# A change to a kernel

A Trainium2 kernel in raw Bass. Each change is traced through the code before it is run; then its result is given, and at the end why.

## The inputs

The reference program's inputs, by name, type and shape:

~~~text
x: float32 [16, 128, 128]
ctx_1024: float32 [16, 77, 128]
mask_BxS2_bf1: bool [16, 77]
g_xattn: float32 [2]
g_ffn: float32 [2]
L0_xattn_Wq: float32 [128, 16, 64]
L0_xattn_Wk: float32 [128, 16, 64]
L0_xattn_Wv: float32 [128, 16, 64]
L0_xattn_Wo: float32 [16, 64, 128]
L0_ffn_gate_w: float32 [128, 8]
L0_ffn_c_fc: float32 [8, 128, 512]
L0_ffn_fc_bias: float32 [8, 1, 512]
L0_ffn_c_proj: float32 [8, 512, 128]
L0_ffn_proj_bias: float32 [8, 1, 128]
L1_xattn_Wq: float32 [128, 128]
L1_xattn_bq: float32 [128]
L1_xattn_Wk: float32 [128, 128]
L1_xattn_bk: float32 [128]
L1_xattn_Wv: float32 [128, 128]
L1_xattn_bv: float32 [128]
L1_xattn_Wo: float32 [128, 128]
L1_xattn_bo: float32 [128]
L1_ffn_gate_w: float32 [16, 128]
L1_ffn_Wg: float32 [16, 256, 128]
L1_ffn_Wu: float32 [16, 256, 128]
L1_ffn_Wd: float32 [16, 128, 256]
L1_ffn_Ws_g: float32 [256, 128]
L1_ffn_Ws_u: float32 [256, 128]
L1_ffn_Ws_d: float32 [128, 256]
~~~

## The kernel

This version passes the check below. Parts that the changes do not touch are left out, as marked.

~~~python
from contextlib import ExitStack
import numpy as np
import concourse.bass as bass
from concourse import mybir
ALU = mybir.AluOpType
ACT = mybir.ActivationFunctionType
AX = mybir.AxisListType.X
F32 = mybir.dt.float32
BF16 = mybir.dt.bfloat16
U32 = mybir.dt.uint32
U8 = mybir.dt.uint8
P = 128
NB = 16
TK = 77
NH = 16
GH = 4
NG = NH // GH
D0 = 64
D1 = P // NH
BANK = 512
E0 = 8
F0 = 512
CAP0 = int(1.25 * NB * P * 2 / E0)
ST0 = CAP0 // P
E1 = 16
F1 = 256
CAP1 = int(P * 2.0 / E1)
SLOTS1 = E1 * CAP1
TILES0 = E0 * ST0
KEY = 2 * NB * P
ROUND = 1.5 * 2.0 ** 30
MINUS = -10000.0
EPS = 1e-5
KM_CHUNKS = [(0, 6), (6, 5), (11, 5)]
STOP = 4
C_ID, C_TRI, C_HM, C_REV, C_IOTA, C_KEY, C_BLK, C_PI, C_MR, C_END = np.cumsum([0, P, P, NH, E0, P, E0 * ST0, 2 * NB, 1, 1])
def constants():
    c = np.zeros((P, C_END), np.float32)
    c[:, C_ID:C_TRI] = np.eye(P)
    c[:, C_TRI:C_HM] = np.triu(np.ones((P, P)), 1)
    c[np.arange(P), C_HM + np.arange(P) // D1] = 1.0
    c[:, C_REV:C_IOTA] = E0 - np.arange(E0)
    c[:, C_IOTA:C_KEY] = np.arange(P)
    c[:, C_KEY:C_BLK] = (P * np.arange(ST0)[None, :] - KEY * (E0 - np.arange(E0))[:, None]).ravel()
    c[:, C_BLK:C_PI] = 1 + np.arange(2 * NB)
    c[:, C_PI] = np.arange(P)
    c[0, C_MR], c[1, C_MR] = 9984.0, 16.0
    return c
def ge(eng, sem, value):
    if isinstance(value, int) and value <= 0:
        return
    eng.wait_ge(sem, value)
def sweep(eng, n, step):
    step(0, 0)
    step(1, 1)
    with eng.Fori(0, (n - 4) // 2) as i:
        step(i * 2 + 2, 0)
        step(i * 2 + 3, 1)
    step(n - 2, 0)
    step(n - 1, 1)
def is_last(b, n):
    return isinstance(b, int) and b == n - 1
def program(nc, x, ctxT, maskb, gates, consts, w0kq, w0v, w0o, gw0, fc0, fb0, pj0, pb0,
            w1q, w1k, w1v, w1o, b1q, b1k, b1v, b1o, gw1, wg1, wu1, wd1, wsg, wsu, wsd, out):
    xn_dram = nc.dram_tensor("normalised_rows", (NB * P, P), F32, kind="Internal").ap()
    y_dram = nc.dram_tensor("expert_results", (2 * NB * P, P), F32, kind="Internal").ap()
    with ExitStack() as stack:
        def sb(name, shape, dt=F32):
            return stack.enter_context(nc.sbuf_tensor(name, shape, dt))
        def sem(name):
            return stack.enter_context(nc.semaphore(name))
        bank = [stack.enter_context(nc.psum_tensor(f"bank{i}", [P, BANK], F32)) for i in range(8)]
        def part(big, start, shape):
            n = int(np.prod(shape))
            v = big[:, start:start + n]
            if len(shape) > 1:
                names = "abcd"[:len(shape)]
                v = v.rearrange(f"p ({' '.join(names)}) -> p {' '.join(names)}",
                                **{k: s for k, s in zip(names[1:], shape[1:])})
            return v, start + n
        xr = sb("xr", [P, NB, P])
# ... lines 82 to 85 left out
        gate_t = sb("gate_t", [P, 4])
# ... lines 87 to 94 left out
        big_a = sb("big_a", [P, NB * NH * TK])
        km = big_a[:, :].rearrange("p (b h t) -> p b h t", b=NB, h=NH)
        big_b = sb("big_b", [P, NB * NH * (D0 + 1)])
# ... lines 98 to 100 left out
        xs = sb("xs", [P, 2, P])
        xnT = sb("xnT", [P, 2, P])
# ... lines 103 to 105 left out
        pT = sb("pT", [P, 2, GH, P])
        rs = sb("rs", [P, 2, GH])
        on = sb("on", [P, 2, NH * D0])
# ... lines 109 to 115 left out
        after_attention1 = o
# ... lines 117 to 162 left out
        xn4T, o = part(big_a, o, (NB, P))
        hot1, o = part(big_a, o, (NB, E1, CAP1))
        o1 = 0
        sc1, o1 = part(big_a, o1, (NB, E1))
        sel1, o1 = part(big_a, o1, (NB, E1))
        pos1, o1 = part(big_a, o1, (NB, E1))
        w1t, o1 = part(big_a, o1, (NB, E1))
        o2 = 0
        xt1, o2 = part(big_b, o2, (E1, NB, CAP1))
        eo1, o2 = part(big_b, o2, (NB, E1, CAP1))
        ohs, o2 = part(big_b, o2, (2, SLOTS1))
        sT, o2 = part(big_b, o2, (2, P))
        sT2, o2 = part(big_b, o2, (2, P))
        g1, o2 = part(big_b, o2, (2, BANK))
        h1, o2 = part(big_b, o2, (2, BANK))
        wgu, o2 = part(big_b, o2, (2, 2, F1))
        wdd, o2 = part(big_b, o2, (2, F1 // P, P))
        ows, o2 = part(big_b, o2, (2, SLOTS1))
        owT, o2 = part(big_b, o2, (2, 2, P))
        eos, o2 = part(big_b, o2, (2, SLOTS1))
        eoT, o2 = part(big_b, o2, (2, 2, P))
        gs, o2 = part(big_b, o2, (2, F1))
        hs, o2 = part(big_b, o2, (2, F1))
        yo, o2 = part(big_b, o2, (2, P))
        assert o <= NB * NH * TK and o2 <= NB * NH * (D0 + 1)
        gw1s = sb("gw1s", [P, E1])
        mx1 = sb("mx1", [P, NB])
        sel1b = sb("sel1b", [P, NB, E1], BF16)
        top8 = sb("top8", [P, 2, 8])
        wss = sb("wss", [P, 3, F1])
        names = """x_in con_in gate_in ctx_in w0v_in w0o_in small_in pb_in mask_in w1_in
# ... lines 194 to 199 left out
            fe_even fe_odd xe_even xe_odd t_ps t_ready up_ps up_ready dn_ps y_ready x2_ready
            xn4_ready x4_ps x4_ready lg1_ps sc1_in sc1_exp sc1_ready st_ps st_sb sel_ready se_ps
            sel_rows pos_ps hot_ready xst_ready gt_ps gt_ready
            we_even we_odd gu_ps ge_ready h_ready eo_ps eo_ready
            ow_ready es_ready tt_ps tt_ready et_ready sgu_ps sg_ready sh_ready fin_ps y_out_ready out_even out_odd""".split()
        S = {n: sem(n) for n in names}
        def attention_sems(k):
            return {n: sem(f"a{k}_{n}") for n in
                    """xs_ready xt_ps xnT_ready q_ps qT_ready kb_ready sc_ready max_ready sub_ready exp_ready
                    pt_ps pT_ready po_ps rcp_ready on_ready ot_ps oT_ready wo_done x_ready""".split()}
# ... lines 210 to 214 left out
        def attention_pe(pe, L):
            s, dh, k1 = L["sem"], L["dh"], L["k"] == 1
            def turn_x(b, p):
                pe.wait_ge(s["xs_ready"], b + 1)
                ge(pe, s["qT_ready"] if k1 else s["xnT_ready"], b)
                pe.transpose(b_xt[:, 0:P], xs[:, p, :], ident).then_inc(s["xt_ps"], 1)
            def queries(b, p):
                pe.wait_ge(s["xnT_ready"], b + 1)
                pe.matmul(b_xt[:, 0:P], w1[:, 0, :], xnT[:, p, :], start=True, stop=True).then_inc(s["q_ps"], 1)
            def scores(b, g, p):
                u = b * NG + g
# ... lines 226 to 231 left out
                if k1:
                    pe.matmul(o, qT[:, p, :], kbd[:, p, GH * g:GH * g + GH, :], start=True, stop=False)
                    pe.matmul(o.rearrange("p (h t) -> p h t", h=GH), ones[:, :],
                              mrow[:, b:b + 1, :].broadcast_to([P, GH, TK]) if isinstance(b, int)
                              else mrow[:, bass.ds(b, 1), :].broadcast_to([P, GH, TK]),
                              start=False, stop=True).then_inc(s["sc_ready"], 1)
                else:
                    pe.matmul(o, xnT[:, p, :], km[:, b, GH * g:GH * g + GH, :],
                              start=True, stop=True).then_inc(s["sc_ready"], 1)
            def turn_p(b, g):
                u = b * NG + g
                pe.wait_ge(s["exp_ready"], u + 1)
                ge(pe, s["pT_ready"], u - 1)
                for h in range(GH):
                    last = pe.transpose(b_pt[g % 2][0:TK, P * h:P * h + P], pr[:, g % 2, h, :], ident)
                last.then_inc(s["pt_ps"], 1)
            def values(b, g):
                u = b * NG + g
                pe.wait_ge(s["pT_ready"], u + 1)
                ge(pe, s["on_ready"], u)
                for h in range(GH):
                    last = pe.matmul(b_po[:, h * (dh + 1):(h + 1) * (dh + 1)], pT[:, g % 2, h, :],
                                     L["v"][:, b, GH * g + h, :], start=True, stop=True)
                last.then_inc(s["po_ps"], 1)
            nhalf, chunks = L["nhalf"], L["chunks"]
            def turn_o(b, p, hf):
                n = b * nhalf + hf
                pe.wait_ge(s["on_ready"], b * NG + (hf + 1) * (NG // nhalf))
                ge(pe, s["oT_ready"], n)
                for c in range(chunks):
                    at = P * (hf * chunks + c)
                    last = pe.transpose(b_ot[:, P * c:P * c + P], on[:, p, at:at + P], ident)
                last.then_inc(s["ot_ps"], 1)
            def project(b, hf):
                n = b * nhalf + hf
                pe.wait_ge(s["oT_ready"], n + 1)
                if hf == 0:
                    ge(pe, s["x_ready"], b)
                for c in range(chunks):
                    last = pe.matmul(b_y[:, 0:P], oT[:, hf, P * c:P * c + P], L["wo"][:, hf * chunks + c, :],
                                     start=(hf == 0 and c == 0), stop=(hf == nhalf - 1 and c == chunks - 1))
                last.then_inc(s["wo_done"], 1)
# ... lines 274 to 309 left out
            def stage(b, p):
                ge(dve, s["xt_ps"], b - 1)
                nc.vector.tensor_scalar(xs[:, p, :], xr[:, b, :], mean[:, b:b + 1] if isinstance(b, int) else mean[:, bass.ds(b, 1)],
                                        rstd[:, b:b + 1] if isinstance(b, int) else rstd[:, bass.ds(b, 1)],
                                        ALU.subtract, ALU.mult).then_inc(s["xs_ready"], 1)
            def softmax_in(b, g):
                u = b * NG + g
                dve.wait_ge(s["sc_ready"], u + 1)
                ge(dve, s["sub_ready"], u - 1)
                sc = b_sc[g % 2][:, 0:GH * TK].rearrange("p (h t) -> p h t", h=GH)
                nc.vector.tensor_reduce(nmx[:, g % 2, :], sc, AX, ALU.max, negate=True).then_inc(s["max_ready"], 1)
                dve.wait_ge(s["max_ready"], u + 1)
                ge(dve, s["pt_ps"], u - 1)
                nc.vector.tensor_tensor(pr[:, g % 2, :, :], sc,
                                        nmx[:, g % 2, :].unsqueeze(2).broadcast_to([P, GH, TK]),
                                        ALU.add).then_inc(s["sub_ready"], 1)
            def normalise(b, g, p):
                u = b * NG + g
                dve.wait_ge(s["po_ps"], u + 1)
                ge(dve, s["on_ready"], u - 1)
                po = b_po[:, 0:GH * (dh + 1)].rearrange("p (h d) -> p h d", h=GH)
                nc.vector.reciprocal(rs[:, g % 2, :], po[:, :, dh]).then_inc(s["rcp_ready"], 1)
                dve.wait_ge(s["rcp_ready"], u + 1)
                if g == 0:
                    ge(dve, s["ot_ps"], (b - 1) * nhalf)
                o = on[:, p, GH * g * dh:GH * (g + 1) * dh].rearrange("p (h d) -> p h d", h=GH)
                nc.vector.tensor_tensor(o, po[:, :, 0:dh], rs[:, g % 2, :].unsqueeze(2).broadcast_to([P, GH, dh]),
                                        ALU.mult).then_inc(s["on_ready"], 1)
# ... lines 338 to 346 left out
                    nc.vector.tensor_tensor(xr[:, b, :], ytmp[:, :], xr[:, b, :], ALU.add).then_inc(s["x_ready"], 1)
# ... lines 348 to 350 left out
            def stats_of(b):
                dve.wait_ge(s["x_ready"], b + 1)
                nc.vector.bn_stats(st[:, b, :], xr[:, b, :]).then_inc(S["stats"], 1)
            base = chain[0]
            def chain_at(b):
                return b + (base + 1)
# ... lines 357 to 378 left out
            def x_out(b, p):
                act.wait_ge(s["xt_ps"], b + 1)
                if k1:
                    ge(act, s["q_ps"], b - 1)
                else:
                    ge(act, s["sc_ready"], (b - 1) * NG)
                nc.scalar.activation(xnT[:, p, :], b_xt[:, 0:P], ACT.Copy).then_inc(s["xnT_ready"], 1)
            def q_out(b, p):
                act.wait_ge(s["q_ps"], b + 1)
                ge(act, s["sc_ready"], (b - 1) * NG)
                nc.scalar.activation(qT[:, p, :], b_xt[:, 0:P], ACT.Identity, bias=bq1[:, :],
                                     scale=D1 ** -0.5).then_inc(s["qT_ready"], 1)
            def o_out(b, hf):
                n = b * nhalf + hf
                act.wait_ge(s["ot_ps"], n + 1)
                if nhalf == 2:
                    ge(act, s["wo_done"], n - 1)
                else:
                    ge(act, s["wo_done"], n)
                nc.scalar.activation(oT[:, hf, 0:P * chunks], b_ot[:, 0:P * chunks],
                                     ACT.Copy).then_inc(s["oT_ready"], 1)
# ... lines 400 to 427 left out
        def link(dve, ins):
            chain[0] += 1
            ins.then_inc(S["dve_chain"], 1)
            dve.wait_ge(S["dve_chain"], chain[0])
# ... lines 432 to 452 left out
        def layer_norm_root(act, n):
            act.wait_ge(S["ln_var"], n)
            nc.scalar.activation(lnw[:, 4, :], lnw[:, 3, :], ACT.Sqrt).then_inc(S["ln_std"], 1)
        block = stack.enter_context(nc.Block())
        @block.sync
        def _(sp):
# ... lines 459 to 463 left out
            def head(h, p):
                ge(sp, S["m_ps"], h - 1)
                src = w0kq[h] if isinstance(h, int) else w0kq[h]
                sp.dma_start(wkq[0:D0, p, :, :], src).then_inc(S["wkq_odd" if p else "wkq_even"], 16)
# ... lines 468 to 478 left out
            sp.dma_start(gw1s[:, :], gw1).then_inc(S["small_in"], 16)
            sp.dma_start(wss[:, 0, :], wsg).then_inc(S["small_in"], 16)
            sp.dma_start(wss[:, 1, :], wsu).then_inc(S["small_in"], 16)
            sp.dma_start(wss[:, 2, :].rearrange("p (c d) -> p c d", c=F1 // P),
                         wsd.rearrange("(c p) d -> p c d", p=P)).then_inc(S["small_in"], 16)
# ... lines 484 to 489 left out
                def expert(e, p):
                    ge(sp, S["dn_ps"], (e - 1) * 2)
                    sp.dma_start(fbr[:, p, :], fb0[e]).then_inc(S["fe_odd" if p else "fe_even"], 16)
                    sp.dma_start(fc[:, p, :], fc0[e]).then_inc(S["fe_odd" if p else "fe_even"], 16)
                    sp.dma_start(pj[:, p, :, :], pj0[e].rearrange("(c p) d -> p c d", p=P)).then_inc(S["fe_odd" if p else "fe_even"], 16)
# ... lines 495 to 500 left out
                                     y_dram.rearrange("(k b p) d -> k p b d", k=2, p=P)[k][:, 4 * q:4 * q + 4, :]
                                     ).then_inc(S[f"y_in{q}"], 16)
            if STOP >= 4:
                sp.wait_ge(S["x2_ready"], 2 * NB)
                def expert1(e, p):
                    ge(sp, S["eo_ps"], e - 1)
                    w = S["we_odd" if p else "we_even"]
                    sp.dma_start(wgu[:, p, 0, :], wg1[e]).then_inc(w, 16)
                    sp.dma_start(wgu[:, p, 1, :], wu1[e]).then_inc(w, 16)
                    sp.dma_start(wdd[:, p, :, :], wd1[e].rearrange("(c p) d -> p c d", p=P)).then_inc(w, 16)
                sweep(sp, E1, expert1)
                def put_out(b, p):
                    sp.wait_ge(S["y_out_ready"], b + 1)
                    sp.dma_start(out.rearrange("(b p) d -> b p d", p=P)[b], yo[:, p, :]).then_inc(S["out_odd" if p else "out_even"], 16)
                sweep(sp, NB, put_out)
                sp.wait_ge(S["out_even"], 16 * NB // 2)
                sp.wait_ge(S["out_odd"], 16 * NB // 2)
            else:
                if STOP == 1:
# ... lines 520 to 522 left out
                if STOP == 3:
                    sp.wait_ge(S["stats"], NB * 4)
                sp.dma_start(out.rearrange("(b p) d -> p b d", p=P), xr[:, :, :]).then_inc(S["out_even"], 16)
                sp.wait_ge(S["out_even"], 16)
        @block.gpsimd
        def _(pool):
            g = nc.gpsimd
            g.memset(wkq[:, :, :, :], 0.0).then_inc(S["pads_ready"], 1)
            g.memset(big_b[:, :], 0.0).then_inc(S["v0_ready"], 1)
            g.memset(pT[:, :, :, :], 0.0).then_inc(S["zero_ready"], 1)
            pool.wait_ge(S["v0_ready"], 1)
            pool.dma_start(y_dram.rearrange("(p k) d -> p (k d)", p=P), big_b[:, 0:2 * NB * P]).then_inc(S["zero_dram"], 16)
            g.memset(ones[:, :], 1.0).then_inc(S["zero_ready"], 1)
            pool.wait_ge(S["zero_dram"], 16)
            g.memset(v0[:, :, :, D0:D0 + 1], 1.0).then_inc(S["v0_ready"], 1)
            if STOP >= 2:
                pool.wait_ge(layers[0]["sem"]["sc_ready"], NB * NG)
                g.memset(v1[:, :, :, :], 0.0).then_inc(S["pool_chain"], 1)
                pool.wait_ge(S["pool_chain"], 1)
                g.memset(v1[:, :, :, D1:D1 + 1], 1.0).then_inc(S["pool_chain"], 1)
                pool.wait_ge(S["key_ready"], 1)
                g.tensor_tensor(in_tile[:, 1, :, :], in_tile[:, 0, :, :],
                                con[:, C_BLK:C_PI].unsqueeze(2).broadcast_to([P, 2 * NB, TILES0]),
                                ALU.mult).then_inc(S["hi_ready"], 1)
                def rows_in(e):
                    if e >= 2:
                        pool.wait_ge(S["t_ps"], e - 1)
                    for t in range(ST0):
                        n = e * ST0 + t
                        pool.indirect_dma_start(xe[:, e % 2, t, :], None, xn_dram,
                                                bass.IndirectOffsetOnAxis(ap=idx_get[:, n:n + 1], axis=0),
                                                bounds_check=NB * P - 1, oob_is_err=False
                                                ).then_inc(S["xe_odd" if e % 2 else "xe_even"], 16)
                def results_out(e):
                    pool.wait_ge(S["y_ready"], e * 2 + 2)
                    for t in range(ST0):
                        n = e * ST0 + t
                        pool.indirect_dma_start(y_dram, bass.IndirectOffsetOnAxis(ap=idx_put[:, n:n + 1], axis=0),
                                                ye[:, e % 2, t, :], None, bounds_check=2 * NB * P - 1,
                                                oob_is_err=False).then_inc(S["put_odd" if e % 2 else "put_even"], 16)
                pool.wait_ge(S["rows_out"], 16 * NB // 4)
                pool.wait_ge(S["get_ready"], 1)
                for e in range(3):
                    rows_in(e)
                pool.wait_ge(S["put_ready"], 1)
                for e in range(E0):
                    results_out(e)
                    if e + 3 < E0:
                        rows_in(e + 3)
            if STOP >= 3:
                s = layers[1]["sem"]
                pool.wait_ge(S["k1_ready"], 1)
                def keys(b, p):
                    ge(pool, s["sc_ready"], (b - 1) * NG)
                    kb = kT1[:, b:b + 1, :] if isinstance(b, int) else kT1[:, bass.ds(b, 1), :]
                    g.tensor_tensor(kbd[:, p, :, :], kb.broadcast_to([P, NH, TK]),
                                    con[:, C_HM:C_REV].unsqueeze(2).broadcast_to([P, NH, TK]),
                                    ALU.mult).then_inc(s["kb_ready"], 1)
                sweep(pool, NB, keys)
            if STOP >= 4:
                pool.wait_ge(S["xn4_ready"], NB)
                def rows(b, p):
                    ge(pool, S["gt_ps"], b - 1)
                    g.tensor_copy(xs[:, p, :], xn4[:, b, :]).then_inc(S["xst_ready"], 1)
                sweep(pool, NB, rows)
                pool.wait_ge(S["eo_ready"], E1)
                def results(b, p):
                    ge(pool, S["tt_ps"], b - 1)
                    g.tensor_copy(eos[:, p, :], eo1[:, b, :, :].rearrange("p e c -> p (e c)")).then_inc(S["es_ready"], 1)
                sweep(pool, NB, results)
        @block.scalar
        def _(act):
            a = nc.scalar
            layer_norm_root(act, 1)
            act.wait_ge(S["gate_in"], 16)
            a.activation(gate_t[:, :], gate_raw[:, :], ACT.Tanh).then_inc(S["gate_ready"], 1)
            def m_out(h, p):
                act.wait_ge(S["m_ps"], h + 1)
                ge(act, S["km_ps"], (h - 1) * 3)
                a.activation(m_sb[:, p, :], bank[p][:, 0:P], ACT.Copy).then_inc(S["m_ready"], 1)
            m_out(0, 0)
            def head(h, p):
                if not is_last(h, NH):
                    m_out(h + 1, 1 - p)
            sweep(act, NH, head)
            act.wait_ge(S["v0_ready"], 2)
            for b in range(NB):
                act.wait_ge(S["v_ps"], 2 * b + 2)
                a.activation(v0[0:TK, b, 8:16, 0:D0], bank[(2 * b + 1) % 8][0:TK, :].rearrange("p (h d) -> p h d", h=8),
                             ACT.Copy).then_inc(S["v_act"], 1)
            act.wait_ge(S["zero_ready"], 2)
            attention_act(act, layers[0])
            if STOP >= 2:
                layer_norm_root(act, 2)
                for q in range(NB // 4):
                    act.wait_ge(S["xt_ps"], q + 1)
                    a.activation(xnTa[:, 4 * q:4 * q + 4, :], bank[q % 2][:, :].rearrange("p (b t) -> p b t", b=4),
                                 ACT.Copy).then_inc(S["xt_ready"], 1)
                act.wait_ge(S["ew_in"], 1)
                a.activation(ew[:, 1, :], ew[:, 0, :], ACT.Exp).then_inc(S["ew_ready"], 1)
# ... lines 623 to 630 left out
                def expert(e, p):
                    act.wait_ge(S["fe_odd" if p else "fe_even"], (e - p) * 24 + 48)
                    for n in range(8):
                        act.wait_ge(S["up_ps"], e * 8 + n + 1)
                        if n == 0:
                            ge(act, S["dn_ps"], (e - 1) * 2)
                        c, w = n // 2, n % 2
                        a.activation(hT[:, p, c, 320 * w:320 * w + 320], bank[2 + n % 4][:, 0:320], ACT.Gelu,
                                     bias=fbr[:, p, c:c + 1]).then_inc(S["up_ready"], 1)
# ... lines 640 to 644 left out
            if STOP >= 4:
                layer_norm_root(act, 4)
                for q in range(NB // 4):
                    act.wait_ge(S["x4_ps"], q + 1)
                    a.activation(xn4T[:, 4 * q:4 * q + 4, :], bank[q % 2][:, :].rearrange("p (b t) -> p b t", b=4),
                                 ACT.Copy).then_inc(S["x4_ready"], 1)
                act.wait_ge(S["sc1_in"], 1)
                a.activation(sc1[:, :, :], sc1[:, :, :], ACT.Exp).then_inc(S["sc1_exp"], 1)
                act.wait_ge(S["st_ps"], 1)
                a.activation(sT[:, :, :], bank[3][:, 0:2 * P].rearrange("p (k t) -> p k t", k=2),
                             ACT.Copy).then_inc(S["st_sb"], 1)
                def expert1(e, p):
                    act.wait_ge(S["gu_ps"], e + 1)
                    ge(act, S["h_ready"], e - 1)
                    a.activation(g1[:, p, :], bank[p][:, :], ACT.Gelu).then_inc(S["ge_ready"], 1)
                sweep(act, E1, expert1)
                def batch1(b, p):
                    act.wait_ge(S["tt_ps"], b + 1)
                    ge(act, S["fin_ps"], b - 1)
                    a.activation(eoT[:, p, :, :], bank[2 + p][:, 0:2 * P].rearrange("p (k d) -> p k d", k=2),
                                 ACT.Copy).then_inc(S["et_ready"], 1)
                    act.wait_ge(S["sgu_ps"], b + 1)
                    ge(act, S["sh_ready"], b - 1)
                    a.activation(gs[:, p, :], bank[4 + p][:, 0:F1], ACT.Gelu).then_inc(S["sg_ready"], 1)
                sweep(act, NB, batch1)
        @block.vector
        def _(dve):
            v = nc.vector
            dve.wait_ge(S["x_in"], 16)
            for b in range(NB):
                v.bn_stats(st[:, b, :], xr[:, b, :]).then_inc(S["stats"], 1)
            layer_norm(dve)
            dve.wait_ge(S["con_in"], 16)
            v.tensor_copy(tri[:, :], con[:, C_TRI:C_HM]).then_inc(S["consts_ready"], 1)
            def head(h, p):
                for c, (b0, nb) in enumerate(KM_CHUNKS):
                    dve.wait_ge(S["km_ps"], h * 3 + c + 1)
                    v.tensor_copy(km[:, b0:b0 + nb, h, :], bank[2 + 3 * p + c][:, 0:nb * TK].rearrange("p (b t) -> p b t", b=nb)
                                  ).then_inc(S["km_dve"], 1)
# ... lines 684 to 697 left out
                def wide(a, n=NB):
                    return a.unsqueeze(2).broadcast_to([P, n, E0])
                def row(a, n=NB):
                    return con[:, a:a + E0].unsqueeze(1).broadcast_to([P, n, E0])
# ... lines 702 to 782 left out
                def turned(e, p):
                    dve.wait_ge(S["t_ps"], e + 1)
                    ge(dve, S["up_ps"], (e - 1) * 8)
                    v.tensor_copy(xeT[:, p, 0:BANK], bank[0][:, :]).then_inc(S["t_ready"], 1)
                    v.tensor_copy(xeT[:, p, BANK:CAP0], bank[1][:, 0:P]).then_inc(S["t_ready"], 1)
# ... lines 788 to 815 left out
            if STOP >= 4:
# ... lines 817 to 847 left out
                for b in range(NB):
                    v.tensor_tensor(hot1[:, b, :, :], pos1[:, b, :].unsqueeze(2).broadcast_to([P, E1, CAP1]),
                                    con[:, C_IOTA:C_IOTA + CAP1].unsqueeze(1).broadcast_to([P, E1, CAP1]),
                                    ALU.is_equal).then_inc(S["hot_ready"], 1)
                def gathered(b, p):
                    dve.wait_ge(S["gt_ps"], b + 1)
                    v.tensor_copy(xt1[:, :, b, :], bank[6 + p][:, 0:SLOTS1].rearrange("p (e c) -> p e c", e=E1)
                                  ).then_inc(S["gt_ready"], 1)
                sweep(dve, NB, gathered)
                def expert1(e, p):
                    dve.wait_ge(S["ge_ready"], e + 1)
                    ge(dve, S["eo_ps"], e - 1)
                    v.tensor_tensor(h1[:, p, :], g1[:, p, :], bank[2 + p][:, :], ALU.mult).then_inc(S["h_ready"], 1)
                    dve.wait_ge(S["eo_ps"], e + 1)
                    v.tensor_copy(eo1[:, :, e, :], bank[4 + p][:, 0:SLOTS1].rearrange("p (b c) -> p b c", b=NB)
                                  ).then_inc(S["eo_ready"], 1)
                sweep(dve, E1, expert1)
                dve.wait_ge(S["hot_ready"], NB)
                def weigh(b, p):
                    ge(dve, S["tt_ps"], b - 1)
                    wb = w1t[:, b:b + 1, :] if isinstance(b, int) else w1t[:, bass.ds(b, 1), :]
                    v.tensor_tensor(ows[:, p, :].rearrange("p (e c) -> p e c", e=E1), hot1[:, b, :, :],
                                    wb.rearrange("p o e -> p (o e)").unsqueeze(2).broadcast_to([P, E1, CAP1]),
                                    ALU.mult).then_inc(S["ow_ready"], 1)
                weigh(0, 0)
                def batch1(b, p):
                    if not is_last(b, NB):
                        weigh(b + 1, 1 - p)
                    dve.wait_ge(S["tt_ps"], b + 1)
                    ge(dve, S["fin_ps"], b - 1)
                    v.tensor_copy(owT[:, p, :, :], bank[p][:, 0:2 * P].rearrange("p (k d) -> p k d", k=2)
                                  ).then_inc(S["tt_ready"], 1)
                    dve.wait_ge(S["sg_ready"], b + 1)
                    v.tensor_tensor(hs[:, p, :], gs[:, p, :], bank[4 + p][:, F1:2 * F1], ALU.mult).then_inc(S["sh_ready"], 1)
                    dve.wait_ge(S["fin_ps"], b + 1)
                    ge(dve, S["out_odd" if p else "out_even"], (b - p) * 8)
                    v.scalar_tensor_tensor(yo[:, p, :], bank[6 + p][:, 0:P], gate_t[:, 3:4], xr[:, b, :],
                                           ALU.mult, ALU.add).then_inc(S["y_out_ready"], 1)
                sweep(dve, NB, batch1)
        @block.tensor
        def _(pe):
            def fold(h, p):
                pe.wait_ge(S["wkq_odd" if p else "wkq_even"], (h - p) * 8 + 16)
                ge(pe, S["m_ready"], h - 1)
                pe.matmul(bank[p][:, 0:P], wkq[:, p, 0, :], wkq[:, p, 1, :], start=True, stop=True).then_inc(S["m_ps"], 1)
            def keys(h, p):
                pe.wait_ge(S["m_ready"], h + 1)
                ge(pe, S["km_dve"], (h - 1) * 3)
                for c, (b0, nb) in enumerate(KM_CHUNKS):
                    pe.matmul(bank[2 + 3 * p + c][:, 0:nb * TK], m_sb[:, p, :], ctx_sb[:, b0 * TK:(b0 + nb) * TK],
                              start=True, stop=True).then_inc(S["km_ps"], 1)
            pe.wait_ge(S["ctx_in"], 16)
            fold(0, 0)
            def head(h, p):
                if not is_last(h, NH):
                    fold(h + 1, 1 - p)
                keys(h, p)
            sweep(pe, NH, head)
            pe.wait_ge(S["w0v_in"], 16)
            pe.wait_ge(S["km_dve"], 3 * NH)
            for b in range(NB):
                for hf in range(2):
# ... lines 910 to 912 left out
                    pe.matmul(bank[n % 8][0:TK, :], ctx_sb[:, b * TK:(b + 1) * TK], wv0[:, hf * BANK:(hf + 1) * BANK],
                              start=True, stop=True).then_inc(S["v_ps"], 1)
            pe.wait_ge(S["v_act"], NB)
            pe.wait_ge(S["v_dve"], NB)
# ... lines 917 to 919 left out
            if STOP >= 2:
# ... lines 921 to 965 left out
                def turn(e, p):
                    pe.wait_ge(S["xe_odd" if p else "xe_even"], (e - p) * (8 * ST0) + 16 * ST0)
                    ge(pe, S["t_ready"], e * 2)
                    for k in range(ST0):
                        last = pe.transpose(bank[k // 4][:, P * (k % 4):P * (k % 4) + P], xe[:, p, k, :], ident)
                    last.then_inc(S["t_ps"], 1)
                turn(0, 0)
                pe.wait_ge(S["put_ready"], 1)
                def expert(e, p):
                    pe.wait_ge(S["fe_odd" if p else "fe_even"], (e - p) * 24 + 48)
                    pe.wait_ge(S["t_ready"], e * 2 + 2)
                    for n in range(8):
# ... lines 978 to 982 left out
                        pe.matmul(bank[2 + n % 4][:, 0:320], fc[:, p, P * c:P * c + P], xeT[:, p, 320 * w:320 * w + 320],
                                  start=True, stop=True).then_inc(S["up_ps"], 1)
                    if not is_last(e, E0):
                        turn(e + 1, 1 - p)
# ... lines 987 to 1001 left out
            if STOP >= 4:
                s1 = layers[1]["sem"]
                pe.wait_ge(s1["sub_ready"], NB * NG)
                pe.wait_ge(s1["pT_ready"], NB * NG)
                for q in range(NB // 4):
                    pe.wait_ge(S["xn4_ready"], 4 * q + 4)
# ... lines 1008 to 1013 left out
                        pe.wait_ge(S["x4_ready"], b // 4 + 1)
                    last = pe.matmul(bank[2][:, b * E1:(b + 1) * E1], xn4T[:, b, :], gw1s[:, :], start=True, stop=True)
                last.then_inc(S["lg1_ps"], 1)
                pe.wait_ge(S["sc1_ready"], 1)
                sc_rows = sc1[:, :, :].rearrange("p b e -> p (b e)")
                for r in range(2):
                    last = pe.transpose(bank[3][:, P * r:P * r + P], sc_rows[:, P * r:P * r + P], ident)
                last.then_inc(S["st_ps"], 1)
                pe.wait_ge(S["sel_ready"], 1)
                chosen = sT2 if (CAP1 // 8) % 2 == 0 else sT
                for r in range(2):
                    last = pe.transpose(bank[4][:, P * r:P * r + P], chosen[:, r, :], ident)
                last.then_inc(S["se_ps"], 1)
                pe.wait_ge(S["sel_rows"], 1)
                pe.matmul(bank[5][:, 0:2 * P], tri[:, :], sel1b[:, :, :].rearrange("p b e -> p (b e)"),
                          start=True, stop=True).then_inc(S["pos_ps"], 1)
                pe.wait_ge(S["hot_ready"], NB)
                def gather(b, p):
                    pe.wait_ge(S["xst_ready"], b + 1)
                    ge(pe, S["gt_ready"], b - 1)
                    pe.matmul(bank[6 + p][:, 0:SLOTS1], xs[:, p, :], hot1[:, b, :, :].rearrange("p e c -> p (e c)"),
                              start=True, stop=True).then_inc(S["gt_ps"], 1)
                sweep(pe, NB, gather)
                pe.wait_ge(S["gt_ready"], NB)
                def up(e, p):
                    pe.wait_ge(S["we_odd" if p else "we_even"], (e - p) * 24 + 48)
                    ge(pe, S["h_ready"], e - 1)
                    xe_ = xt1[:, e, :, :].rearrange("p b c -> p (b c)")
                    for k in range(2):
                        for c in range(F1 // P):
                            last = pe.matmul(bank[2 * k + p][:, SLOTS1 * c:SLOTS1 * (c + 1)],
                                             wgu[:, p, k, P * c:P * c + P], xe_, start=True, stop=True)
                    last.then_inc(S["gu_ps"], 1)
                def down(e, p):
                    pe.wait_ge(S["h_ready"], e + 1)
                    ge(pe, S["eo_ready"], e - 1)
                    for c in range(F1 // P):
                        last = pe.matmul(bank[4 + p][:, 0:SLOTS1], wdd[:, p, c, :], h1[:, p, SLOTS1 * c:SLOTS1 * (c + 1)],
                                         start=(c == 0), stop=(c == F1 // P - 1))
                    last.then_inc(S["eo_ps"], 1)
                up(0, 0)
                def expert1(e, p):
                    if not is_last(e, E1):
                        up(e + 1, 1 - p)
                    down(e, p)
                sweep(pe, E1, expert1)
                pe.wait_ge(S["eo_ready"], E1)
                def batch1(b, p):
                    ge(pe, S["sh_ready"], b - 1)
                    for k in range(2):
                        for c in range(F1 // P):
                            last = pe.matmul(bank[4 + p][:, F1 * k + P * c:F1 * k + P * c + P], wss[:, k, P * c:P * c + P],
                                             xn4T[:, b, :], start=True, stop=True)
                    last.then_inc(S["sgu_ps"], 1)
                    pe.wait_ge(S["ow_ready"], b + 1)
                    pe.wait_ge(S["es_ready"], b + 1)
                    ge(pe, S["tt_ready"], b - 1)
                    ge(pe, S["et_ready"], b - 1)
                    for r in range(2):
                        pe.transpose(bank[p][:, P * r:P * r + P], ows[:, p, P * r:P * r + P], ident)
                        last = pe.transpose(bank[2 + p][:, P * r:P * r + P], eos[:, p, P * r:P * r + P], ident)
                    last.then_inc(S["tt_ps"], 1)
                def combine(b, p):
                    pe.wait_ge(S["tt_ready"], b + 1)
                    pe.wait_ge(S["et_ready"], b + 1)
                    ge(pe, S["y_out_ready"], b - 1)
                    y = bank[6 + p][:, 0:P]
                    for r in range(2):
                        pe.matmul(y, owT[:, p, r, :], eoT[:, p, r, :], start=(r == 0), stop=False)
                    pe.wait_ge(S["sh_ready"], b + 1)
                    for c in range(F1 // P):
                        last = pe.matmul(y, hs[:, p, P * c:P * c + P], wss[:, 2, P * c:P * c + P], start=False,
                                         stop=(c == F1 // P - 1))
                    last.then_inc(S["fin_ps"], 1)
                batch1(0, 0)
                def turn1(b, p):
                    if not is_last(b, NB):
                        batch1(b + 1, 1 - p)
                    combine(b, p)
                sweep(pe, NB, turn1)
def kernel(**inputs):
# ... lines 1095 to 1115 left out
        wg1=c(a["L1_ffn_Wg"].transpose(0, 2, 1)), wu1=c(a["L1_ffn_Wu"].transpose(0, 2, 1)),
        wd1=c(a["L1_ffn_Wd"].transpose(0, 2, 1)),
# ... lines 1118 to 1120 left out
    aps = {n: nc.dram_tensor(n, v.shape, mybir.dt.from_np(v.dtype), kind="ExternalInput").ap()
           for n, v in arrays.items()}
    aps["out"] = nc.dram_tensor("out", (NB * P, P), F32, kind="ExternalOutput").ap()
# ... lines 1124 to 1127 left out
~~~

## The check

Each version is built for the chip and then run in the instruction-level simulator with its race detector on. The run must end, and the outputs must be finite and agree with the reference within bounds. A version can fail by a data race, a semaphore race, a deadlock, NaN or inf, wrong values, a read of memory that it has not written, or a refusal by the build. The simulator fills memory that was never written with NaN and refuses most reads of bytes that still belong to an earlier tile. The race detector takes semaphore waits and drains, with what follows from them, as order. Queue order serves between TensorE's matmuls and transposes, except in the row-tile case below; on another engine it does not order a compute instruction's write after an earlier compute instruction's read, whatever the distance. It also counts as data races, when nothing orders them, two engines on one PSUM bank and 32-partition quadrant, reads included; two matmuls from different row tiles of one tiling mode into one bank and quadrant; and two Pool instructions in which different Q7 cores both read or both write the same 16 partitions, the cores being counted from each operand's start partition. A wait on an engine's compute instruction covers its earlier compute instructions. Most reads of SBUF or PSUM bytes last written under another tensor's name are refused, padding included.

## Change 1, to the kernel above

~~~diff
--- before.py
+++ after.py
@@ -163,28 +163,26 @@
         xn4T, o = part(big_a, o, (NB, P))
         hot1, o = part(big_a, o, (NB, E1, CAP1))
         o1 = 0
+        xt1, o1 = part(big_a, o1, (E1, NB, CAP1))
+        eo1, o1 = part(big_a, o1, (NB, E1, CAP1))
         sc1, o1 = part(big_a, o1, (NB, E1))
         sel1, o1 = part(big_a, o1, (NB, E1))
         pos1, o1 = part(big_a, o1, (NB, E1))
         w1t, o1 = part(big_a, o1, (NB, E1))
+        ring, o1 = part(big_a, o1, (2, 3, F1))
+        ows, o1 = part(big_a, o1, (2, SLOTS1))
         o2 = 0
-        xt1, o2 = part(big_b, o2, (E1, NB, CAP1))
-        eo1, o2 = part(big_b, o2, (NB, E1, CAP1))
-        ohs, o2 = part(big_b, o2, (2, SLOTS1))
-        sT, o2 = part(big_b, o2, (2, P))
-        sT2, o2 = part(big_b, o2, (2, P))
-        g1, o2 = part(big_b, o2, (2, BANK))
-        h1, o2 = part(big_b, o2, (2, BANK))
-        wgu, o2 = part(big_b, o2, (2, 2, F1))
-        wdd, o2 = part(big_b, o2, (2, F1 // P, P))
-        ows, o2 = part(big_b, o2, (2, SLOTS1))
-        owT, o2 = part(big_b, o2, (2, 2, P))
-        eos, o2 = part(big_b, o2, (2, SLOTS1))
-        eoT, o2 = part(big_b, o2, (2, 2, P))
-        gs, o2 = part(big_b, o2, (2, F1))
-        hs, o2 = part(big_b, o2, (2, F1))
-        yo, o2 = part(big_b, o2, (2, P))
-        assert o <= NB * NH * TK and o2 <= NB * NH * (D0 + 1)
+        wexp, o2 = part(big_b, o2, (E1, 3, F1))
+        hsall, o2 = part(big_b, o2, (F1 // P, NB * P))
+        g1, h1 = on[:, 0, :].rearrange("p (k n) -> p k n", k=2), on[:, 1, :].rearrange("p (k n) -> p k n", k=2)
+        sT, sT2 = (pT[:, i, :, :].rearrange("p h q -> p (h q)")[:, 0:2 * P].rearrange("p (k t) -> p k t", k=2) for i in range(2))
+        o3 = after_attention1
+        owT, o3 = part(big_a, o3, (2, 2, P))
+        eos, o3 = part(big_a, o3, (2, SLOTS1))
+        eoT, o3 = part(big_a, o3, (2, 2, P))
+        hss, o3 = part(big_a, o3, (2, F1))
+        yo = xnT
+        assert o <= NB * NH * TK and o1 <= after_attention1 and o2 <= NB * NH * (D0 + 1) and o3 <= after_attention1 + NB * P
         gw1s = sb("gw1s", [P, E1])
         mx1 = sb("mx1", [P, NB])
         sel1b = sb("sel1b", [P, NB, E1], BF16)
@@ -200,8 +198,8 @@
             fe_even fe_odd xe_even xe_odd t_ps t_ready up_ps up_ready dn_ps y_ready x2_ready
             xn4_ready x4_ps x4_ready lg1_ps sc1_in sc1_exp sc1_ready st_ps st_sb sel_ready se_ps
             sel_rows pos_ps hot_ready xst_ready gt_ps gt_ready
-            we_even we_odd gu_ps ge_ready h_ready eo_ps eo_ready
-            ow_ready es_ready tt_ps tt_ready et_ready sgu_ps sg_ready sh_ready fin_ps y_out_ready out_even out_odd""".split()
+            we_in ring_ready gu_ps ge_ready h_ready eo_ps eo_ready
+            ow_ready es_ready tt_ps tt_ready et_ready sgu_ps sg_act sg_out sh_ready fin_ps y_out_ready out_even out_odd""".split()
         S = {n: sem(n) for n in names}
         def attention_sems(k):
             return {n: sem(f"a{k}_{n}") for n in
@@ -501,14 +499,11 @@
                                      y_dram.rearrange("(k b p) d -> k p b d", k=2, p=P)[k][:, 4 * q:4 * q + 4, :]
                                      ).then_inc(S[f"y_in{q}"], 16)
             if STOP >= 4:
-                sp.wait_ge(S["x2_ready"], 2 * NB)
-                def expert1(e, p):
-                    ge(sp, S["eo_ps"], e - 1)
-                    w = S["we_odd" if p else "we_even"]
-                    sp.dma_start(wgu[:, p, 0, :], wg1[e]).then_inc(w, 16)
-                    sp.dma_start(wgu[:, p, 1, :], wu1[e]).then_inc(w, 16)
-                    sp.dma_start(wdd[:, p, :, :], wd1[e].rearrange("(c p) d -> p c d", p=P)).then_inc(w, 16)
-                sweep(sp, E1, expert1)
+                sp.dma_start(wexp[:, :, 0, :], wg1.rearrange("e p f -> p e f")).then_inc(S["we_in"], 16)
+                sp.dma_start(wexp[:, :, 1, :], wu1.rearrange("e p f -> p e f")).then_inc(S["we_in"], 16)
+                for c in range(F1 // P):
+                    sp.dma_start(wexp[:, :, 2, P * c:P * c + P], wd1[:, P * c:P * c + P, :].rearrange("e p d -> p e d")
+                                 ).then_inc(S["we_in"], 16)
                 def put_out(b, p):
                     sp.wait_ge(S["y_out_ready"], b + 1)
                     sp.dma_start(out.rearrange("(b p) d -> b p d", p=P)[b], yo[:, p, :]).then_inc(S["out_odd" if p else "out_even"], 16)
@@ -585,10 +580,25 @@
                     ge(pool, S["gt_ps"], b - 1)
                     g.tensor_copy(xs[:, p, :], xn4[:, b, :]).then_inc(S["xst_ready"], 1)
                 sweep(pool, NB, rows)
+                for n in range(8):
+                    pool.wait_ge(S["sg_act"], 2 * n + 2)
+                    g.tensor_tensor(hsall[:, n % 2, BANK * (n // 2):BANK * (n // 2 + 1)], g1[:, n % 2, :], h1[:, n % 2, :],
+                                    ALU.mult).then_inc(S["sg_out"], 1)
+                pool.wait_ge(S["we_in"], 16 * 4)
+                def weights(e, p):
+                    ge(pool, S["eo_ps"], e - 1)
+                    w = wexp[:, e:e + 1, :, :] if isinstance(e, int) else wexp[:, bass.ds(e, 1), :, :]
+                    g.tensor_copy(ring[:, p, :, :], w.rearrange("p o k f -> p (o k) f")).then_inc(S["ring_ready"], 1)
+                sweep(pool, E1, weights)
                 pool.wait_ge(S["eo_ready"], E1)
                 def results(b, p):
                     ge(pool, S["tt_ps"], b - 1)
                     g.tensor_copy(eos[:, p, :], eo1[:, b, :, :].rearrange("p e c -> p (e c)")).then_inc(S["es_ready"], 1)
+                    ge(pool, S["fin_ps"], b - 1)
+                    hb = hsall.rearrange("p c (b t) -> p b c t", b=NB)
+                    hb = hb[:, b:b + 1, :, :] if isinstance(b, int) else hb[:, bass.ds(b, 1), :, :]
+                    g.tensor_copy(hss[:, p, :].rearrange("p (c t) -> p c t", c=F1 // P), hb.rearrange("p o c t -> p (o c) t")
+                                  ).then_inc(S["sh_ready"], 1)
                 sweep(pool, NB, results)
         @block.scalar
         def _(act):
@@ -653,6 +663,16 @@
                 act.wait_ge(S["st_ps"], 1)
                 a.activation(sT[:, :, :], bank[3][:, 0:2 * P].rearrange("p (k t) -> p k t", k=2),
                              ACT.Copy).then_inc(S["st_sb"], 1)
+                for n in range(8):
+                    act.wait_ge(S["sgu_ps"], n + 1)
+                    ge(act, S["sg_out"], n - 1)
+                    a.activation(g1[:, n % 2, :], bank[6][:, :], ACT.Gelu).then_inc(S["sg_act"], 1)
+                    a.activation(h1[:, n % 2, :], bank[7][:, :], ACT.Copy).then_inc(S["sg_act"], 1)
+                for b in range(NB):
+                    act.wait_ge(S["gt_ps"], b + 1)
+                    a.activation(xt1[:, :, b, :], bank[b % 2][:, 0:SLOTS1].rearrange("p (e c) -> p e c", e=E1),
+                                 ACT.Copy).then_inc(S["gt_ready"], 1)
+                act.wait_ge(S["sg_out"], 8)
                 def expert1(e, p):
                     act.wait_ge(S["gu_ps"], e + 1)
                     ge(act, S["h_ready"], e - 1)
@@ -663,9 +683,6 @@
                     ge(act, S["fin_ps"], b - 1)
                     a.activation(eoT[:, p, :, :], bank[2 + p][:, 0:2 * P].rearrange("p (k d) -> p k d", k=2),
                                  ACT.Copy).then_inc(S["et_ready"], 1)
-                    act.wait_ge(S["sgu_ps"], b + 1)
-                    ge(act, S["sh_ready"], b - 1)
-                    a.activation(gs[:, p, :], bank[4 + p][:, 0:F1], ACT.Gelu).then_inc(S["sg_ready"], 1)
                 sweep(act, NB, batch1)
         @block.vector
         def _(dve):
@@ -849,11 +866,6 @@
                     v.tensor_tensor(hot1[:, b, :, :], pos1[:, b, :].unsqueeze(2).broadcast_to([P, E1, CAP1]),
                                     con[:, C_IOTA:C_IOTA + CAP1].unsqueeze(1).broadcast_to([P, E1, CAP1]),
                                     ALU.is_equal).then_inc(S["hot_ready"], 1)
-                def gathered(b, p):
-                    dve.wait_ge(S["gt_ps"], b + 1)
-                    v.tensor_copy(xt1[:, :, b, :], bank[6 + p][:, 0:SLOTS1].rearrange("p (e c) -> p e c", e=E1)
-                                  ).then_inc(S["gt_ready"], 1)
-                sweep(dve, NB, gathered)
                 def expert1(e, p):
                     dve.wait_ge(S["ge_ready"], e + 1)
                     ge(dve, S["eo_ps"], e - 1)
@@ -877,11 +889,9 @@
                     ge(dve, S["fin_ps"], b - 1)
                     v.tensor_copy(owT[:, p, :, :], bank[p][:, 0:2 * P].rearrange("p (k d) -> p k d", k=2)
                                   ).then_inc(S["tt_ready"], 1)
-                    dve.wait_ge(S["sg_ready"], b + 1)
-                    v.tensor_tensor(hs[:, p, :], gs[:, p, :], bank[4 + p][:, F1:2 * F1], ALU.mult).then_inc(S["sh_ready"], 1)
                     dve.wait_ge(S["fin_ps"], b + 1)
                     ge(dve, S["out_odd" if p else "out_even"], (b - p) * 8)
-                    v.scalar_tensor_tensor(yo[:, p, :], bank[6 + p][:, 0:P], gate_t[:, 3:4], xr[:, b, :],
+                    v.scalar_tensor_tensor(yo[:, p, :], bank[4 + p][:, 0:P], gate_t[:, 3:4], xr[:, b, :],
                                            ALU.mult, ALU.add).then_inc(S["y_out_ready"], 1)
                 sweep(dve, NB, batch1)
         @block.tensor
@@ -1014,11 +1024,22 @@
                         pe.wait_ge(S["x4_ready"], b // 4 + 1)
                     last = pe.matmul(bank[2][:, b * E1:(b + 1) * E1], xn4T[:, b, :], gw1s[:, :], start=True, stop=True)
                 last.then_inc(S["lg1_ps"], 1)
+                pe.wait_ge(s1["x_ready"], NB)
+                def shared_up(n):
+                    ge(pe, S["sg_act"], 2 * n)
+                    for k in range(2):
+                        last = pe.matmul(bank[6 + k][:, :], wss[:, k, P * (n % 2):P * (n % 2) + P],
+                                         xn4T[:, 4 * (n // 2):4 * (n // 2) + 4, :], start=True, stop=True)
+                    last.then_inc(S["sgu_ps"], 1)
+                shared_up(0)
+                shared_up(1)
                 pe.wait_ge(S["sc1_ready"], 1)
                 sc_rows = sc1[:, :, :].rearrange("p b e -> p (b e)")
                 for r in range(2):
                     last = pe.transpose(bank[3][:, P * r:P * r + P], sc_rows[:, P * r:P * r + P], ident)
                 last.then_inc(S["st_ps"], 1)
+                for n in range(2, 6):
+                    shared_up(n)
                 pe.wait_ge(S["sel_ready"], 1)
                 chosen = sT2 if (CAP1 // 8) % 2 == 0 else sT
                 for r in range(2):
@@ -1027,28 +1048,30 @@
                 pe.wait_ge(S["sel_rows"], 1)
                 pe.matmul(bank[5][:, 0:2 * P], tri[:, :], sel1b[:, :, :].rearrange("p b e -> p (b e)"),
                           start=True, stop=True).then_inc(S["pos_ps"], 1)
-                pe.wait_ge(S["hot_ready"], NB)
+                shared_up(6)
+                shared_up(7)
                 def gather(b, p):
+                    pe.wait_ge(S["hot_ready"], b + 1)
                     pe.wait_ge(S["xst_ready"], b + 1)
                     ge(pe, S["gt_ready"], b - 1)
-                    pe.matmul(bank[6 + p][:, 0:SLOTS1], xs[:, p, :], hot1[:, b, :, :].rearrange("p e c -> p (e c)"),
+                    pe.matmul(bank[p][:, 0:SLOTS1], xs[:, p, :], hot1[:, b, :, :].rearrange("p e c -> p (e c)"),
                               start=True, stop=True).then_inc(S["gt_ps"], 1)
                 sweep(pe, NB, gather)
                 pe.wait_ge(S["gt_ready"], NB)
                 def up(e, p):
-                    pe.wait_ge(S["we_odd" if p else "we_even"], (e - p) * 24 + 48)
+                    pe.wait_ge(S["ring_ready"], e + 1)
                     ge(pe, S["h_ready"], e - 1)
                     xe_ = xt1[:, e, :, :].rearrange("p b c -> p (b c)")
                     for k in range(2):
                         for c in range(F1 // P):
                             last = pe.matmul(bank[2 * k + p][:, SLOTS1 * c:SLOTS1 * (c + 1)],
-                                             wgu[:, p, k, P * c:P * c + P], xe_, start=True, stop=True)
+                                             ring[:, p, k, P * c:P * c + P], xe_, start=True, stop=True)
                     last.then_inc(S["gu_ps"], 1)
                 def down(e, p):
                     pe.wait_ge(S["h_ready"], e + 1)
                     ge(pe, S["eo_ready"], e - 1)
                     for c in range(F1 // P):
-                        last = pe.matmul(bank[4 + p][:, 0:SLOTS1], wdd[:, p, c, :], h1[:, p, SLOTS1 * c:SLOTS1 * (c + 1)],
+                        last = pe.matmul(bank[4 + p][:, 0:SLOTS1], ring[:, p, 2, P * c:P * c + P], h1[:, p, SLOTS1 * c:SLOTS1 * (c + 1)],
                                          start=(c == 0), stop=(c == F1 // P - 1))
                     last.then_inc(S["eo_ps"], 1)
                 up(0, 0)
@@ -1059,12 +1082,6 @@
                 sweep(pe, E1, expert1)
                 pe.wait_ge(S["eo_ready"], E1)
                 def batch1(b, p):
-                    ge(pe, S["sh_ready"], b - 1)
-                    for k in range(2):
-                        for c in range(F1 // P):
-                            last = pe.matmul(bank[4 + p][:, F1 * k + P * c:F1 * k + P * c + P], wss[:, k, P * c:P * c + P],
-                                             xn4T[:, b, :], start=True, stop=True)
-                    last.then_inc(S["sgu_ps"], 1)
                     pe.wait_ge(S["ow_ready"], b + 1)
                     pe.wait_ge(S["es_ready"], b + 1)
                     ge(pe, S["tt_ready"], b - 1)
@@ -1077,12 +1094,12 @@
                     pe.wait_ge(S["tt_ready"], b + 1)
                     pe.wait_ge(S["et_ready"], b + 1)
                     ge(pe, S["y_out_ready"], b - 1)
-                    y = bank[6 + p][:, 0:P]
+                    y = bank[4 + p][:, 0:P]
                     for r in range(2):
                         pe.matmul(y, owT[:, p, r, :], eoT[:, p, r, :], start=(r == 0), stop=False)
                     pe.wait_ge(S["sh_ready"], b + 1)
                     for c in range(F1 // P):
-                        last = pe.matmul(y, hs[:, p, P * c:P * c + P], wss[:, 2, P * c:P * c + P], start=False,
+                        last = pe.matmul(y, hss[:, p, P * c:P * c + P], wss[:, 2, P * c:P * c + P], start=False,
                                          stop=(c == F1 // P - 1))
                     last.then_inc(S["fin_ps"], 1)
                 batch1(0, 0)
~~~

### Trace

1. Hunks in order.
- Layout: `xt1, eo1, sc1, sel1, pos1, w1t, ring, ows` go to `big_a` from 0. `wexp, hsall` take `big_b`. `g1, h1` become views of `on`, `sT, sT2` of `pT`, and `yo` of `xnT`. `owT, eos, eoT, hss` start at `after_attention1`.
- Semaphores: `we_even`, `we_odd`, `sg_ready` leave; `we_in`, `ring_ready`, `sg_act`, `sg_out` come.
- Sync queue: the `x2_ready` wait goes, and four DMAs fill all of `wexp`.
- Pool: eight products into `hsall`, a weight copy per expert into `ring`, and `hss` per batch.
- ACT: a loop of eight pairs reads banks 6 and 7, then 16 gather copies read banks 0 and 1; the `gs` step leaves.
- DVE: `gathered` and the `hs` product leave; `yo` reads bank 4+p.
- PE: `shared_up(0..7)` is threaded between the routing steps; the gather uses bank p; the expert reads `ring`; the shared matmuls leave `batch1`; combine uses bank 4+p.

2. Space. The `big_a` front is 4096 + 4096 + 4·256 + 1536 + 512 = 11264 floats, to be at most `after_attention1`. That value is in left-out lines, so this assert cannot be formed. `big_b` holds 12288 + 4096 = 16384 of 16640. The third group is 4·512 = 2048 = NB·P, exactly the bound. Views: `on[:, 0, :]` is 1024 wide, giving [P, 2, 512]; a `pT` half is 512 wide, cut to 256. Shapes agree.

3. Does dropping `sp.wait_ge(S["x2_ready"], 2 * NB)` let `wexp` land on live bytes? The `y_in` loads sit just before it on the same queue, and the Trainium skill's DMA page says that two DMAs on one queue are not ordered in their writes. Whether the `y_in` destination or other layer 0 expert buffers lie in `big_b` is in left-out lines. It stays a possibility and is not guessed at.

4. Are the overlays on `on`, `pT` and `xnT` dead? PE takes `pe.wait_ge(s1["x_ready"], NB)` before `shared_up(0)`, and ACT writes `g1` only after `sgu_ps`. The last `x_ready` follows the final projection, hence the final transposes of `on`. `sT` is written after `st_ps`, which PE increments after that same wait. `yo` is written after `fin_ps`, later still. These hold.

5. Operands of `shared_up`: stationary `wss[:, k, 128 columns]`, moving `xn4T[:, 4j:4j+4, :]` of 512 columns, output one full bank in 512 fp32. That is one bank per matmul, legal. `xn4T` is complete, since the logits loop took `x4_ready` up to 4 at b = 12 (the opening lines of that loop are left out, but the wait is printed).

6. Now the handshake of `shared_up`, run by hand. PE: `ge(pe, S["sg_act"], 2 * n)`, two matmuls into banks 6 and 7, `sgu_ps` +1. ACT: `act.wait_ge(S["sgu_ps"], n + 1)`, `ge(act, S["sg_out"], n - 1)`, then two activations, each `sg_act` +1.
- n = 0: the PE wait value is 0, and `ge` returns without a wait. `sgu_ps` becomes 1.
- n = 1: PE waits for `sg_act` >= 2, which means that both ACT activations of n = 0 have run.
- n = 7: PE waits for 14; Pool must have given `sg_out` >= 6 for ACT's n = 7.
The counts are consistent in themselves. The question is where each loop sits in its queue.

7. PE order, as printed: `last.then_inc(S["lg1_ps"], 1)`, the `x_ready` wait, `shared_up(0)`, `shared_up(1)`, `pe.wait_ge(S["sc1_ready"], 1)`, two transposes into bank 3, `last.then_inc(S["st_ps"], 1)`, then `shared_up(2..5)`. So `st_ps` is incremented only after `shared_up(1)` has passed its wait for `sg_act` >= 2.

8. ACT order, as printed: four `x4_ready` copies, the `sc1_in` wait and Exp, `act.wait_ge(S["st_ps"], 1)`, the copy to `sT`, and only then `for n in range(8)` with the `sg_act` increments. So ACT's first `sg_act` increment lies behind `st_ps` >= 1.

9. Can anything else break this? `sg_act` is a new name, incremented only in that ACT loop. `st_ps` is incremented in one printed place, by PE. The waits are carried out by each engine's own stream in program order; PE's reordering covers weight loads only, and matmuls stay in order. So PE stands at `shared_up(1)` with `sg_act` = 0, needing 2, and ACT stands at `st_ps` = 0, needing 1. Neither value can change: a cycle of two engines, on every schedule. Bank depth gives no slack either, since both n share banks 6 and 7 and the wait is for 2·n rather than 2·(n − 1).

10. Who else stops? DVE can finish Exp's follow-up and give `sc1_ready`, then lacks `st_sb`. Pool does its copies up to `gt_ps`, which never comes: `rows(2)` needs `gt_ps` >= 1. The sync queue waits for `y_out_ready`. All wait behind the pair.

11. Remaining places, briefly. `gather` on banks 0 and 1 follows the `x4_ready` reads, and PE waited for those. `weights(e)` waits for `eo_ps` >= e − 1, so a slot is refilled only after the down matmul of e − 2. In `results`, `hss` waits for `fin_ps` >= b − 1, the last reader of its slot. `combine` on bank 4+p comes after `eo_ready` = 16. `hsall` is written by Pool before `results` copies it, and Pool's `eo_ready` wait covers those writes: ACT takes `sg_out` >= 8 before its `ge_ready` increments, and DVE waits for those before its `eo_ready` increments. None of these adds an earlier fault.

12. Weighing: the cycle in steps 7 to 9 is met on every schedule, in the routing phase of the last layer. The `wexp` load of step 3 would be met earlier in time, but it depends on an unseen layout and is only possible. The assert of step 2 is likewise unseen. The forecast is a deadlock between PE at `shared_up(1)` and ACT at its `st_ps` wait.

Verdict before the run: it deadlocks (chance of passing: 3 in 100).

### Result

The version deadlocked.

~~~text
DeadlockException: Deadlock detected!
simulate(): machine quiescent with 58 timeline(s) still parked — deadlock:
  core 0 I-1422: parked on SemWait { wait: SyncWait { sync_type: semaphore, id: 178, ant_name: Some("st_ps"), wait_mode: sem_ge_imm, wait_value: Some(1), wait_reg: None }, receive_overhead_ns: 8 }
  core 0 I-187: parked on SemWait { wait: SyncWait { sync_type: semaphore, id: 205, ant_name: Some("y_out_ready"), wait_mode: sem_ge_imm, wait_value: Some(1), wait_reg: None }, receive_overhead_ns: 0 }
  core 0 I-2980: parked on SemWait { wait: SyncWait { sync_type: semaphore, id: 179, ant_name: Some("st_sb"), wait_mode: sem_ge_imm, wait_value: Some(1), wait_reg: None }, receive_overhead_ns: 7 }
[cut]
~~~

## Trying a fix

Steps 7 to 9 found this: I-1422 is parked on `st_ps` >= 1, with PE held in `shared_up(1)`; the message is cut before PE's line. A repair must issue `st_ps` first. Likewise, Pool's `sg_out` loop must precede the `rows` sweep, whose `gt_ps` follows `shared_up(7)`.

~~~diff
--- before.py
+++ after.py
@@ -580,9 +580,9 @@
                     ge(pool, S["gt_ps"], b - 1)
                     g.tensor_copy(xs[:, p, :], xn4[:, b, :]).then_inc(S["xst_ready"], 1)
-                sweep(pool, NB, rows)
                 for n in range(8):
                     pool.wait_ge(S["sg_act"], 2 * n + 2)
                     g.tensor_tensor(hsall[:, n % 2, BANK * (n // 2):BANK * (n // 2 + 1)], g1[:, n % 2, :], h1[:, n % 2, :],
                                     ALU.mult).then_inc(S["sg_out"], 1)
+                sweep(pool, NB, rows)
                 pool.wait_ge(S["we_in"], 16 * 4)
                 def weights(e, p):
@@ -1033,5 +1033,4 @@
                     last.then_inc(S["sgu_ps"], 1)
                 shared_up(0)
-                shared_up(1)
                 pe.wait_ge(S["sc1_ready"], 1)
                 sc_rows = sc1[:, :, :].rearrange("p b e -> p (b e)")
@@ -1039,5 +1038,5 @@
                     last = pe.transpose(bank[3][:, P * r:P * r + P], sc_rows[:, P * r:P * r + P], ident)
                 last.then_inc(S["st_ps"], 1)
-                for n in range(2, 6):
+                for n in range(1, 6):
                     shared_up(n)
                 pe.wait_ge(S["sel_ready"], 1)
~~~

PE gives `st_ps` needing only `shared_up(0)`, so ACT reaches its loop. Pool then multiplies without needing `gt_ps`; ACT's n = 3 would otherwise wait for `sg_out` >= 2 behind `rows(2)`. All eight products need no gather, so no cycle is left there. The remaining risk is the `wexp` load without the `x2_ready` wait: if the `y_in` destination lies in `big_b`, a data race shows. A pass is somewhat likelier than not. Chance of passing: 60 in 100.

The patched version passed the check.

The run confirms that the order passes the check; the patched version was not run on a chip, and neither move was tested alone. The patch cures the deadlock but gives up `shared_up(1)` ahead of the `sc1_ready` wait and `rows(0)`, `rows(1)` ahead of the products. "must" twice overstates: ACT's first pair could precede its `st_ps` wait, the products could follow `rows(1)`. "ACT's n = 3" should be n = 2, stopping first at `sg_out` >= 1.

## Why change 1 failed

The rule comes from the code: each engine meets its waits in program order, so engines stop for good when their waits close a cycle: each waits for an increment that lies behind the wait of the next one. Here the cycle has two engines, PE and ACT. Before the change `batch1` on PE issued the shared matmuls and ACT's and DVE's `batch1` read them, all after the routing phase, so no shared-expert wait stood ahead of a routing increment.

The second cycle, not run on its own, joins three queues by the same rule. In the failing order Pool's products follow `rows`, whose later copies need the gather, and the gather follows `shared_up(7)`. PE cannot get that far, since ACT's n = 2 needs the first `sg_out`.

A chip would hang too: the hang page of the Trainium skill names unsatisfiable semaphore waits as a cause.

The trace in hindsight. Steps 7 to 9 decided it, and they hold. The sums 11264, 16384 and 2048 recount.

There is an omission. Step 10 saw that `rows(2)` needs `gt_ps` >= 1, and step 6 that ACT needs `sg_out`, but neither was joined: Pool's product loop after `rows` makes a second cycle, which step 11 passes over. The patched version does not have it.

Steps 2 and 3 left doubts that rest on left-out lines. The build ran, so the asserts held. The patched version leaves the `x2_ready` wait out and passed with the race detector on, so step 3's possibility did not show as a fault there. Step 10's account of DVE rested on left-out lines; the parked `st_sb` agrees with it.

To carry over. When work is threaded between existing steps on one engine, write out the queue order of every engine that takes part. For each awaited increment, old or new, list the waits that stand ahead of it in its own queue, and follow those in turn. No such path may lead back to the wait it began from. Checking pairs is not enough: here PE and ACT close one cycle, and PE, ACT and Pool close another.
